# A change to a kernel

A Trainium2 kernel in raw Bass. Each change is traced through the code before it is run; then its result is given, and at the end why.

## The inputs

From the reference program:

~~~python
kernel_name = 'mk_xattn_seq_d2_seqx_r8_3dee25'
~~~

The reference program's inputs, by name, type and shape:

~~~text
x: float32 [2, 512, 128]
ctx_1024: float32 [2, 77, 128]
L0_xattn_ln1_g: float32 [128]
L0_xattn_ln1_b: float32 [128]
L0_xattn_ln2_g: float32 [128]
L0_xattn_ln2_b: float32 [128]
L0_xattn_ln3_g: float32 [128]
L0_xattn_ln3_b: float32 [128]
L0_xattn_a1_wq: float32 [128, 128]
L0_xattn_a1_wk: float32 [128, 128]
L0_xattn_a1_wv: float32 [128, 128]
L0_xattn_a1_wo: float32 [128, 128]
L0_xattn_a1_bo: float32 [128]
L0_xattn_a2_wq: float32 [128, 128]
L0_xattn_a2_wk: float32 [128, 128]
L0_xattn_a2_wv: float32 [128, 128]
L0_xattn_a2_wo: float32 [128, 128]
L0_xattn_a2_bo: float32 [128]
L0_xattn_ff_w1: float32 [128, 1024]
L0_xattn_ff_b1: float32 [1024]
L0_xattn_ff_w2: float32 [512, 128]
L0_xattn_ff_b2: float32 [128]
L0_xattn_d_q1: float32 [1]
L0_xattn_d_k1: float32 [1]
L0_xattn_d_v1: float32 [1]
L0_xattn_d_w1: float32 [1]
L0_xattn_d_q2: float32 [1]
L0_xattn_d_k2: float32 [1]
L0_xattn_d_v2: float32 [1]
L0_xattn_d_w2: float32 [1]
L1_xattn_W_qkv: float32 [128, 384]
L1_xattn_W_self_out: float32 [128, 128]
L1_xattn_W_q: float32 [128, 128]
L1_xattn_W_kv: float32 [128, 256]
L1_xattn_W_cross_out: float32 [128, 128]
L1_xattn_W1: float32 [128, 512]
L1_xattn_b1: float32 [512]
L1_xattn_W2: float32 [512, 128]
L1_xattn_b2: float32 [128]
L1_xattn_ln1_scale: float32 [128]
L1_xattn_ln1_bias: float32 [128]
L1_xattn_ln2_scale: float32 [128]
L1_xattn_ln2_bias: float32 [128]
L1_xattn_ln3_scale: float32 [128]
L1_xattn_ln3_bias: float32 [128]
~~~

## The kernel

This version passes the check below. Parts that the changes do not touch are left out, as marked.

~~~python
import struct
from contextlib import ExitStack
import concourse.bass as bass
from concourse import mybir
F32 = mybir.dt.float32
BF16 = mybir.dt.bfloat16
FP16 = mybir.dt.float16
ALU = mybir.AluOpType
ACT = mybir.ActivationFunctionType
AX = mybir.AxisListType
P = 128
B, N, M = 2, 512, 77
H, DH = 16, 8
# ... lines 14 to 16 left out
NC = F2 // P
# ... lines 18 to 20 left out
RND = 1.5 * 2.0 ** 23
# ... lines 22 to 34 left out
VROWS = len(LN_NAMES) + F1 // P + F2 // P
# ... lines 36 to 43 left out
def build(nc, ins, out, stop=99):
    ctx = ExitStack()
    with ctx:
        def sb(name, shape, dt=F32):
            return ctx.enter_context(nc.sbuf_tensor(name, shape, dt))
        def sem(name):
            return ctx.enter_context(nc.semaphore(name))
# ... lines 51 to 58 left out
        ident = sb("ident", [P, P])
# ... lines 60 to 63 left out
        headmask = sb("headmask", [P, H])
        ones_row = sb("ones_row", [1, P])
        scal_row = sb("scal_row", [1, 8])
        scal = sb("scal", [P, 8])
        rscal = sb("rscal", [P, 8])
        lgs = sb("lgs", [P, 2])
        ods = sb("ods", [P, 2])
        vrows = sb("vrows", [VROWS, P])
        cols = sb("cols", [P, VROWS])
# ... lines 73 to 80 left out
        ctx_tok = sb("ctx_tok", [M, B, P])
        ctxT = sb("ctxT", [P, B * M])
        qt = sb("qt", [P, N])
        qt2 = sb("qt2", [P, N])
        wqk = qt2[:, 0:2 * P]
        qi = sb("qi", [P, B * N], BF16)
        ki = sb("ki", [P, B * N], BF16)
        vi = sb("vi", [P, B * NB * P], BF16)
        q_st = sb("q_st", [ROWS, B * H * N], BF16)
        k_st = sb("k_st", [P, B * H * N], BF16)
# ... lines 91 to 102 left out
        k2T = sb("k2T", [P, B * M], BF16)
        k2bd = sb("k2bd", [P, B, H, M], BF16)
        v2i = sb("v2i", [M, B, P], BF16)
        kT1 = sb("kT1", [P, B * M])
        k1bd = sb("k1bd", [P, B, H, M])
        v1x = sb("v1x", [M, B * H * VE + 32])
        xs, xn, *xpr = (arena[:, k * H * M:(k + 1) * H * M].rearrange("p (h m) -> p h m", h=H)
                        for k in range(4))
        x16 = sb("x16", [P, H, M], FP16)
# ... lines 112 to 115 left out
        xpT1 = sb("xpT1", [M, H * P])
# ... lines 117 to 121 left out
        v1 = sb("v1", [P, B * NB * H * VE + 32])
        ox = sb("ox", [P, N])
        nm = sb("nm", [P, B, NB * H])
        nm_r = sb("nm_r", [P, 2, NB * H])
        nmp = sb("nmp", [P, NB, PARTS, H], BF16)
        nmT = sb("nmT", [PARTS * H, N], BF16)
        pt1 = arena[:].rearrange("p (r g n) -> p r g n", r=2, g=GH)
        gact = sb("gact", [P, 2, N])
        gact_flat = gact[:].rearrange("p a n -> p (a n)")
        gg = arena[:, GH * HW:GH * HW + NC * B * N].rearrange("p (c n) -> p c n", c=NC)
        ps = ctx.enter_context(nc.psum_tensor("ps", [P, 8, N], F32))
        scr_q = nc.dram_tensor("scr_q", [B, PARTS, P, N], BF16, kind="Internal").ap()
        scr_k = nc.dram_tensor("scr_k", [B, 2 * PARTS - 1, P, N], BF16, kind="Internal").ap()
        scr_m = nc.dram_tensor("scr_m", [B, PARTS * H, N], BF16, kind="Internal").ap()
        ld = {n: sem("ld_" + n) for n in ["x0", "x1", "ln1", "rows", "scal", "w_a1", "w_ctx", "w_a2", "wo", "ctx", "bias", "ff", "l1a", "l1b"]}
        k_ident, k_head, k_rest = (sem("k_" + n) for n in ["ident", "head", "rest"])
        consts_dve = sem("consts_dve")
        cols_ps = sem("cols_ps")
        cols_all = sem("cols_all")
        ln_chain, ln_var, ln_rstd, ln_xhat, ln_T, ln_out = (sem("ln_" + n) for n in
# ... lines 142 to 156 stand in the diff
            ["scores", "max", "sub", "exp", "chain", "norm", "16", "T", "evac", "pv"])
        y_scores, y_max, y_sub, y_exp, y_T, y_evac, y_pv, y_ox, y_oT, y_rec, y_norm = (sem("y_" + n) for n in
            ["scores", "max", "sub", "exp", "T", "evac", "pv", "ox", "oT", "rec", "norm"])
        f_mm, f_act, f_mul, f_out, g_mm, g_act, g_out = (sem("f_" + n) for n in
            ["mm", "act", "mul", "out", "mm1", "act1", "out1"])
        s_hi, s_r, s_mid, s_lo, s_v, s_rows, y_q, s_w = (sem("s_" + n) for n in
            ["hi", "r", "mid", "lo", "v", "rows", "yq", "w"])
        s_scr, k_scr = ([sem(n + str(b)) for b in range(B)] for n in ["s_scr", "k_scr"])
        s_stk = {n + str(b): sem("s_stk_" + n + str(b)) for n in "qk" for b in range(B)}
        m_scores, m_max, m_chain, m_parts, m_T, m_Ts, m_scr, m_row = (sem("m_" + n) for n in
            ["scores", "max", "chain", "parts", "T", "Ts", "scr", "row"])
        p_scores, p_exp, p_pv, p_ox, p_T, p_rec, p_norm = (sem("p_" + n) for n in
            ["scores", "exp", "pv", "ox", "T", "rec", "norm"])
        stored = sem("stored")
        block = ctx.enter_context(nc.Block())
        def tok(b):
            return slice(NB * b, NB * b + NB)
        def feat(b):
            return slice(N * b, N * b + N)
        def glue_banks(stage, b):
            if stage == 1:
                return 6 + b, 6 + b
            if stage == 4 and b == 1:
                return 7, 7
            return 4 * b, 4 * b + 1
# ... lines 182 to 186 left out
        def _(sp):
            xv = ins["x"].rearrange("b (n p) d -> p (b n) d", p=P)
            def row(n, r):
                return sp.dma_start(vrows[r:r + 1, :], ins[n].rearrange("(a n) -> a n", a=1))
# ... lines 191 to 196 left out
            for r in range(2, len(LN_NAMES)):
                row(LN_NAMES[r], r).then_inc(ld["rows"], 16)
            sp.dma_start(vrows[COL_B1_0:COL_B1_1, :], ins["L0_xattn_ff_b1"].rearrange("(a n) -> a n", n=P))\
                .then_inc(ld["rows"], 16)
            sp.dma_start(vrows[COL_B1_1:VROWS, :], ins["L1_xattn_b1"].rearrange("(a n) -> a n", n=P))\
                .then_inc(ld["rows"], 16)
            for n in BIASES:
                sp.dma_start(bias_bc[n][:], ins[n].partition_broadcast(P)).then_inc(ld["bias"], 16)
# ... lines 205 to 214 left out
            for b in range(B if stop > 2 else 0):
# ... lines 216 to 228 left out
                for u in range(PARTS):
                    at = NSH + PARTS * u * DH
                    sp.dma_start(k_st[at:at + PARTS * DH, b * H * N:(b + 1) * H * N],
# ... lines 232 to 244 left out
        def _(pool):
            pool.memset(ident[:], 0.0).then_inc(k_ident, 1)
            pool.memset(neghalf[:], -0.5).then_inc(k_ident, 1)
            pool.memset(ones_row[:], 1.0).then_inc(k_ident, 1)
            pool.wait_ge(k_ident, 3)
            pool.affine_select(out=ident[:], in_=ident[:], compare_op=ALU.not_equal, fill=1.0, base=0,
                               pattern=[[-1, P]], channel_multiplier=1).then_inc(k_ident, 1)
            pool.memset(headmask[:], 1.0).then_inc(k_head, 1)
            pool.wait_ge(k_head, 1)
            pool.affine_select(out=headmask[:], in_=headmask[:], compare_op=ALU.is_ge, fill=0.0, base=0,
                               pattern=[[-DH, H]], channel_multiplier=1).then_inc(k_head, 1)
            pool.wait_ge(k_head, 2)
            pool.affine_select(out=headmask[:], in_=headmask[:], compare_op=ALU.is_ge, fill=0.0, base=DH - 1,
                               pattern=[[DH, H]], channel_multiplier=-1).then_inc(k_head, 1)
# ... lines 259 to 262 left out
            def quantise(i, r, j):
                u = 2 * i + j
                pool.wait_ge(a_rec, u + 1)
                if not (isinstance(i, int) and i < 1):
                    pool.wait_ge(a_quant, u - 1)
                pool.nop(nofuse=True)
                pool.tensor_scalar(prec[:, j, :], rsum[:, j, :], rscal[:, 3:4], None, ALU.mult).then_inc(a_scaled, 1)
                pool.wait_ge(a_scaled, u + 1)
                if not (isinstance(i, int) and i < 2):
                    pool.wait_ge(a_T, u - 3)
                pool.nop(nofuse=True)
                for q in range(2):
                    w = pool.tensor_scalar(p16[:, r, j, q, :], pexp[:, j, q, :], prec[:, j, q:q + 1], H16,
                                           ALU.mult, ALU.add)
                w.then_inc(a_quant, 1)
            rstd_of(0)
            rstd_of(1)
            pool.memset(v1x[:], 1.0).then_inc(k_rest, 1)
            pool.memset(mask_qk[:], 0.0).then_inc(k_rest, 1)
            pool.memset(mask_kq[:], 0.0).then_inc(k_rest, 1)
            pool.wait_ge(k_ident, 4)
            pool.tensor_copy(ident16[:], ident[:]).then_inc(k_rest, 1)
            pool.tensor_copy(identb[:], ident[:]).then_inc(k_rest, 1)
            pool.wait_ge(k_rest, 5)
            pool.affine_select(out=mask_qk[:], in_=mask_qk[:], compare_op=ALU.is_ge, fill=-BIG, base=0,
                               pattern=[[-1, P]], channel_multiplier=1).then_inc(k_rest, 1)
            pool.affine_select(out=mask_kq[:], in_=mask_kq[:], compare_op=ALU.is_ge, fill=-BIG, base=0,
# ... lines 290 to 304 stand in the diff
                    quantise(i, i, j)
            def quantise_heads(first, last):
                with pool.Fori(first, last) as k:
                    for r in range(2):
                        for j in range(2):
                            quantise(2 * k + r, r, j)
            quantise_heads(1, 11)
            rstd_of(2)
            quantise_heads(11, B * H // 2)
            def normalise(v, r):
                pool.wait_ge(x_chain, 3 * v + 3)
                if not (isinstance(v, int) and v == 0):
                    pool.wait_ge(x_16, v)
                pool.nop(nofuse=True)
                pool.tensor_tensor(xn, xpr[r], xrec[:, r, :].unsqueeze(2).to_broadcast([P, H, M]), ALU.mult)\
                    .then_inc(x_norm, 1)
            normalise(0, 0)
            rstd_of(3)
            normalise(1, 1)
            with pool.Fori(1, NB) as k:
                normalise(2 * k, 0)
                normalise(2 * k + 1, 1)
            if stop < 2:
                return
            rstd_of(4)
# ... lines 330 to 336 stand in the diff
            if stop < 3:
                return
            rstd_of(6)
            rstd_of(7)
            pool.wait_ge(c_kv1, 3)
            block_diagonal(kT1, k1bd)
            if stop < 4:
                return
            rstd_of(8)
            rstd_of(9)
            if stop < 5:
                return
            rstd_of(10)
            rstd_of(11)
        @block.scalar
        def _(act):
            for k, n in enumerate(SCALARS):
                act.dma_start(scal_row[0:1, k:k + 1], ins[n].rearrange("(a n) -> a n", a=1)).then_inc(ld["scal"], 16)
            act.dma_start(ctx_tok[:], ins["ctx_1024"].rearrange("b m d -> m b d")).then_inc(ld["ctx"], 16)
            for n in SQUARE[5:7]:
                act.dma_start(wsq[n][:], ins[n]).then_inc(ld["w_ctx"], 16)
            act.dma_start(wkv[:], ins["L1_xattn_W_kv"]).then_inc(ld["w_ctx"], 16)
            def norm_out(g):
# ... lines 360 to 366 stand in the diff
            def out_T(g):
# ... lines 368 to 383 stand in the diff
                if not (isinstance(i, int) and i == 0):
                    act.wait_ge(a_quant, u - 1)
                for q in range(2):
                    nc.scalar.activation(pexp[:, j, q, :], ps[:, 2 * j + q, :], ACT.Exp,
                                         bias=nbias[:, j, q:q + 1], scale=lgs[:, 0:1],
                                         accum_out=psums[:, j, q:q + 1]).then_inc(a_exp, 1)
            def mask_k1(i):
                nc.scalar.activation(k_st[:, bass.ds((H + i) * N, N)], ki[:, feat(1)], ACT.Copy,
# ... lines 392 to 398 stand in the diff
                    exps(i, j)
                mask_k1(i)
            def exp_rest(first, last):
                with act.Fori(first, last) as i:
                    for j in range(2):
                        exps(i, j)
            exp_rest(H, 20)
# ... lines 406 to 412 stand in the diff
                    act.wait_ge(x_norm, v - 1)
                nc.scalar.activation(xpr[r], xs, ACT.Exp, scale=lgs[:, 1:2]).then_inc(x_exp, 1)
            def cross_16(v):
                act.wait_ge(x_norm, v + 1)
                if not (isinstance(v, int) and v == 0):
                    act.wait_ge(x_T, v)
                nc.scalar.activation(x16[:], xn, ACT.Copy, bias=H16).then_inc(x_16, 1)
            cross_exp(0, 0)
            out_T(1)
            cross_exp(1, 1)
            cross_16(0)
            cross_exp(2, 0)
# ... lines 425 to 430 stand in the diff
                cross_16(2 * k - 1)
                cross_exp(2 * k + 1, 1)
                cross_16(2 * k)
            out_T(2)
            cross_16(B * NB - 1)
            norm_out(4)
            out_T(3)
            for b in range(B):
                for c in range(NC):
                    n = NC * b + c
                    act.wait_ge(f_mm, n + 1)
                    if n >= 2:
                        act.wait_ge(f_mul, n - 1)
                    nc.scalar.activation(gact[:, c % 2, :], ps[:, 4 * b + 2 * (c % 2), :], ACT.Gelu,
                                         bias=cols[:, COL_B1_0 + NC + c:COL_B1_0 + NC + c + 1]).then_inc(f_act, 1)
                if b == 0:
                    norm_out(5)
            for b in range(B):
                norm_out(6 + b)
                for w, dst in enumerate([qp[b], kp[b]]):
                    act.wait_ge(proj_done, 8 + 3 * b + w + 1)
                    nc.scalar.activation(dst[:, 0, :], ps[:, 4 * b + 1 + w, :], ACT.Copy).then_inc(s_hi, 1)
                for w, dst in enumerate([qp[b], kp[b]]):
                    act.wait_ge(s_r, 2 * b + w + 1)
                    nc.scalar.activation(dst[:, 1, :], res[:, w, :], ACT.Copy).then_inc(s_mid, 1)
            def shift_rows(b):
# ... lines 457 to 459 left out
                nc.scalar.activation(nmT[:], ps[0:PARTS * H, 0, :].bitcast(BF16)[:, 0:N], ACT.Copy).then_inc(m_Ts, 1)
            def exp_T(i, g, group, r):
# ... lines 462 to 464 left out
                nc.scalar.activation(pt1[:, r, g, 0:N], ps[:, 2, :], ACT.Exp, scale=SCALE).then_inc(p_exp, 1)
                act.wait_ge(p_scores, 3 * i + 2)
                nc.scalar.activation(pt1[:, r, g, N:2 * N], ps[:, 3, :], ACT.Exp, scale=SCALE).then_inc(p_exp, 1)
                act.wait_ge(p_scores, 3 * i + 3)
                nc.scalar.activation(pt1[:, r, g, 2 * N:HW], ps[:, 4, 0:N // 2], ACT.Exp, scale=SCALE)\
                    .then_inc(p_exp, 1)
            def copy_out(group, r):
# ... lines 472 to 474 left out
                nc.scalar.activation(ox[:], ps[:, 5 + r, :], ACT.Copy).then_inc(p_ox, 1)
            def exp_heads(group, r, first=0, last=GH):
                for g in range(first, last):
# ... lines 478 to 480 left out
            def copy_q(b):
                act.wait_ge(proj_done, 14 + b + 1)
                nc.scalar.activation(gact[:, b, :], ps[:, glue_banks(4, b)[1], :], ACT.Copy).then_inc(y_q, 1)
# ... lines 484 to 487 left out
            exp_heads(3, 1, last=1)
            shift_rows(1)
            exp_heads(3, 1, first=1)
            exp_heads(4, 0)
            exp_heads(5, 1, last=1)
            out_T(4)
            exp_heads(5, 1, first=1)
            exp_heads(6, 0, last=2)
            norm_out(8)
            exp_heads(6, 0, first=2)
# ... lines 498 to 503 left out
            def cross1_exp(v, r):
# ... lines 505 to 507 left out
                nc.scalar.activation(xpr[r], xs, ACT.Exp, scale=SCALE).then_inc(y_exp, 1)
            def cross1_copy(v):
                if not (isinstance(v, int) and v == 0):
                    act.wait_ge(y_pv, v)
                for k in range(4):
                    act.wait_ge(y_T, 4 * v + k + 1)
                    nc.scalar.activation(xpT1[:, GH * k * P:GH * (k + 1) * P], ps[0:M, 4 + k % 2, :], ACT.Copy)\
                        .then_inc(y_evac, 1)
            def cross1_ox(v):
# ... lines 517 to 519 left out
                nc.scalar.activation(ox[:], ps[:, 6, :], ACT.Copy).then_inc(y_ox, 1)
# ... lines 521 to 543 left out
            def relu(b):
                for c in range(NC):
                    act.wait_ge(g_mm, NC * b + c + 1)
                    nc.scalar.activation(gg[:, c, feat(b)], ps[:, 4 * b + c, :], ACT.Relu,
                                         bias=cols[:, COL_B1_1 + c:COL_B1_1 + c + 1]).then_inc(g_act, 1)
# ... lines 549 to 553 left out
        def _(pe):
            mm = nc.tensor.matmul
            def norm_T(g):
                b = g % B
                pe.wait_ge(ln_xhat, g + 1)
                for n in range(NB):
                    t = pe.transpose(ps[:, glue_banks(g // B, b)[0], n * P:(n + 1) * P], xhat[:, NB * b + n, :], ident[:])
                t.then_inc(ln_T, 1)
            def project(b, bank, w):
                return mm(ps[:, bank, :], w, nT[:, feat(b)], start=True, stop=True)
            def project_tok(b, bank, w):
                for n in range(NB):
                    t = mm(ps[:, bank, n * P:(n + 1) * P], nT[:, N * b + n * P:N * b + (n + 1) * P], w,
                           start=True, stop=True)
                return t
            def out_T(g):
                b = g % B
                if g < 4:
                    pe.wait_ge(o_tok, g + 1)
                elif g < 6:
                    pe.wait_ge(p_norm, GH * (b + 1))
                else:
                    pe.wait_ge(y_norm, NB * (b + 1))
                for n in range(NB):
                    t = pe.transpose(ps[:, glue_banks(after_attention(g), b)[0], n * P:(n + 1) * P], otok[:, b, n * P:(n + 1) * P], ident[:])
                t.then_inc(o_T, 1)
            def out_proj(g, w):
                b = g % B
                pe.wait_ge(o_Ts, g + 1)
                for n in range(NB):
                    t = mm(ps[:, glue_banks(after_attention(g), b)[1], n * P:(n + 1) * P], oT[:, N * b + n * P:N * b + (n + 1) * P], w,
                           start=True, stop=True)
# ... lines 586 to 595 stand in the diff
                pe.wait_ge(ln_out, b + 1)
                if b == 1:
                    pe.wait_ge(consts_dve, 2)
                project(b, 4 * b + 1, wsq[SQUARE[0]][:]).then_inc(proj_done, 1)
                project(b, 4 * b + 2, wsq[SQUARE[1]][:]).then_inc(proj_done, 1)
                project_tok(b, 4 * b + 3, wsq[SQUARE[2]][:]).then_inc(proj_done, 1)
            pe.wait_ge(ld["ctx"], 16)
            for b in range(B):
                t = pe.transpose(ps[:, 4, M * b:M * b + M], ctx_tok[:, b, :], ident[0:M, 0:M])
            t.then_inc(ctx_T, 1)
            pe.wait_ge(ld["w_ctx"], 48)
            pe.wait_ge(ctx_Ts, 1)
            mm(ps[:, 4, 0:B * M], wsq[SQUARE[5]][:], ctxT[:], start=True, stop=True)
            for b in range(B):
                t = mm(ps[0:M, 4, 256 + b * P:256 + (b + 1) * P], ctxT[:, b * M:(b + 1) * M], wsq[SQUARE[6]][:],
                       start=True, stop=True)
            t.then_inc(c_ready, 1)
            pe.wait_ge(ld["rows"], 16 * len(LN_NAMES))
            pe.transpose(ps[:, 0, 160:160 + VROWS], vrows[:], ident[0:VROWS, 0:VROWS])
            mm(ps[:, 0, 0:B * M], wkv[:, 0:P], ctxT[:], start=True, stop=True)
            for b in range(B):
                t = mm(ps[0:M, 0, 256 + b * P:256 + (b + 1) * P], ctxT[:, b * M:(b + 1) * M], wkv[:, P:2 * P],
                       start=True, stop=True)
            t.then_inc(cols_all, 1)
            def scores(u):
                i, j = u // 2, u % 2
                b = i // H
                if i < H:
                    pe.wait_ge(a_mask, i + 1)
                else:
                    pe.wait_ge(a_mask1, i - H + 1)
                for q in range(2):
# ... lines 628 to 630 left out
                    mm(ps[:, 2 * j + q, :], qi[:, at:at + P], k_st[:, i * N:(i + 1) * N],
                       start=True, stop=True).then_inc(a_scores, 1)
            def transposes(u):
                i, j = u // 2, u % 2
                pe.wait_ge(a_quant, u + 1)
                if u >= 2:
                    pe.wait_ge(a_evac, u - 1)
                for q in range(2):
                    for k in range(NB):
                        at = (q * NB + k) * P
                        t = pe.transpose(bank16(4 + j)[:, at:at + P], p16[:, i % 2, j, q, k * P:(k + 1) * P],
                                         ident16[:])
                t.then_inc(a_T, 1)
            def pv(u):
                i, j = u // 2, u % 2
                b, h = i // H, i % H
                pe.wait_ge(a_evac, u + 1)
                for q in range(2):
                    for k in range(NB):
                        at = (2 * j + q) * P + h * DH
                        w = (NB * b + k) * P + h * DH
# ... lines 652 to 658 stand in the diff
                pe.wait_ge(ld["w_a2"], 16)
                pe.wait_ge(ln_out, 2 + b + 1)
                project(b, glue_banks(1, b)[1], wsq[SQUARE[4]][:]).then_inc(proj_done, 1)
            def cross_scores(v):
                if v:
                    pe.wait_ge(x_sub, v)
                for k in range(4):
                    t = mm(ps[:, k, 0:GH * M], qi[:, v * P:(v + 1) * P],
                           k2bd[:, v // NB, 4 * k:4 * k + 4, :], start=True, stop=True)
                t.then_inc(x_scores, 1)
            def cross_T(v):
                pe.wait_ge(x_16, v + 1)
                if v:
                    pe.wait_ge(x_evac, v)
                for h in range(H):
                    t = pe.transpose(bank16(4 + h // 8)[0:M, (h % 8) * P:(h % 8 + 1) * P], x16[:, h, :], ident16[:])
                t.then_inc(x_T, 1)
            def cross_pv(v):
                pe.wait_ge(x_evac, v + 1)
                for h in range(H):
                    at = (v % NB) * P + h * DH
                    t = mm(ps[:, 6 + v // NB, at:at + DH], xpT[:, h * P:(h + 1) * P],
                           v2i[:, v // NB, h * DH:(h + 1) * DH], start=True, stop=True)
                t.then_inc(x_pv, 1)
            UNITS = 2 * B * H
            for u in range(UNITS + 4):
# ... lines 685 to 692 stand in the diff
                    pv(u - 4)
                if u == 38:
                    pe.wait_ge(ld["wo"], 32)
                    out_T(0)
                if u == 40:
                    out_proj(0, wsq[SQUARE[3]][:])
                if u == 49:
                    norm_T(2)
                if u == 53:
                    project_q0(0)
# ... lines 703 to 715 stand in the diff
                    out_proj(1, wsq[SQUARE[3]][:])
                if v >= 3:
                    cross_pv(v - 3)
                if v == B * NB:
                    pe.wait_ge(x_sub, B * NB)
                    out_T(2)
                if 2 <= v < B * NB + 2:
                    cross_T(v - 2)
                if v == 2:
                    norm_T(3)
                if v == 3:
                    project_q0(1)
                if v == B * NB:
                    out_proj(2, wsq[SQUARE[7]][:])
                if v == B * NB + 1:
                    norm_T(4)
            pe.wait_ge(ld["ff"], 32)
            def first_product(b, chunks):
                pe.wait_ge(ln_out, 4 + b + 1)
                for c in chunks:
# ... lines 736 to 738 left out
                    mm(ps[:, 4 * b + 2 * (c % 2), :], ffw1[:, F2 + c * P:F2 + (c + 1) * P], nT[:, feat(b)],
                       start=True, stop=True)
                    mm(ps[:, 4 * b + 2 * (c % 2) + 1, :], ffw1[:, c * P:(c + 1) * P], nT[:, feat(b)],
                       start=True, stop=True).then_inc(f_mm, 1)
            def second_product(b, w):
                for n in range(NB):
                    for c in range(NC):
                        t = mm(ps[:, 4 * b, n * P:(n + 1) * P], gg[:, c, N * b + n * P:N * b + (n + 1) * P], w[:, c, :],
# ... lines 747 to 758 left out
            norm_T(5)
# ... lines 760 to 762 left out
            norm_T(6)
# ... lines 764 to 767 left out
            norm_T(7)
            project_qkv(1)
            def max_scores(i, blocks):
                for q in blocks:
# ... lines 772 to 775 left out
                    mm(ps[:, bank, 0:n], q_st[:, i * N + q * P:i * N + n], k_st[0:ROWS, i * N:i * N + n],
                       start=True, stop=False)
                    mm(ps[:, bank, q * P:n], identb[:], mask_qk[:], start=False, stop=True).then_inc(m_scores, 1)
# ... lines 779 to 784 left out
            def project_q(b):
                pe.wait_ge(ln_out, 8 + b + 1)
                project(b, glue_banks(4, b)[1], wsq[SQUARE[9]][:]).then_inc(proj_done, 1)
            def scores_T(i, blocks):
                for k in blocks:
# ... lines 790 to 793 left out
                    mm(ps[:, bank, at:at + n], k_st[0:ROWS, i * N + k * P:i * N + (k + 1) * P],
                       q_st[:, i * N + k * P:(i + 1) * N], start=True, stop=False)
                    t = mm(ps[:, bank, at:at + P], identb[:], mask_kq[:], start=False, stop=True)
                    if k != 1:
                        t.then_inc(p_scores, 1)
            def pv1(group):
# ... lines 800 to 803 left out
                for k in range(NB):
                    for g in range(GH):
                        w = (NB * b + k) * H * VE + ((group % GH) * GH + g) * VE
                        t = mm(ps[32 * g:32 * g + 32, 5 + r, k * P:N], v1[:, w:w + 32],
# ... lines 808 to 810 left out
            def out_T1(group):
# ... lines 812 to 814 left out
                for q in range(NB):
                    t = pe.transpose(ps[:, 7, q * P:(q + 1) * P], ox[:, q * P:(q + 1) * P], ident[:])
# ... lines 817 to 834 left out
            for i in range(B * H):
# ... lines 836 to 853 left out
                if i == H + 8:
                    norm_T(8)
# ... lines 856 to 861 left out
            def cross1_scores(v):
                if v:
                    pe.wait_ge(y_sub, v)
                for k in range(4):
                    t = mm(ps[:, k, 0:GH * M], gact[:, v // NB, (v % NB) * P:(v % NB + 1) * P],
                           k1bd[:, v // NB, 4 * k:4 * k + 4, :], start=True, stop=True)
                t.then_inc(y_scores, 1)
            def cross1_T(v):
                pe.wait_ge(y_exp, v + 1)
                for k in range(4):
                    if v or k >= 2:
                        pe.wait_ge(y_evac, 4 * v + k - 1)
                    for g in range(GH):
                        t = pe.transpose(ps[0:M, 4 + k % 2, g * P:(g + 1) * P], xpr[v % 2][:, GH * k + g, :], ident[:])
                    t.then_inc(y_T, 1)
            def cross1_pv(v):
# ... lines 878 to 880 left out
                for k in range(4):
                    for g in range(GH):
                        h = 4 * k + g
                        w = ((v // NB) * H + h) * VE
                        t = mm(ps[32 * g:32 * g + 32, 6, k * P:(k + 1) * P], v1x[:, w:w + 32],
# ... lines 886 to 888 left out
            def cross1_oT(v):
# ... lines 890 to 894 left out
                for k in range(4):
                    t = pe.transpose(ps[:, 7, k * P:(k + 1) * P], ox[:, k * P:(k + 1) * P], ident[:])
                t.then_inc(y_oT, 1)
            pe.wait_ge(c_bd, 4)
            pe.wait_ge(y_q, 1)
            for v in range(B * NB + 3):
# ... lines 901 to 914 left out
                if v == 1:
                    norm_T(9)
# ... lines 917 to 921 left out
                if v == B * NB + 1:
                    norm_T(10)
            if stop < 5:
                return
            def first_product1(b):
                pe.wait_ge(ln_out, 10 + b + 1)
                for c in range(NC):
                    mm(ps[:, 4 * b + c, :], w1[:, c * P:(c + 1) * P], nT[:, feat(b)], start=True, stop=True)\
                        .then_inc(g_mm, 1)
            pe.wait_ge(ld["l1b"], 32)
            first_product1(0)
            out_T(7)
            out_proj(7, wsq[SQUARE[10]][:])
            pe.wait_ge(g_act, NC)
            second_product(0, w2).then_inc(g_out, 1)
            norm_T(11)
            first_product1(1)
            pe.wait_ge(g_act, 2 * NC)
            second_product(1, w2).then_inc(g_out, 1)
        @block.vector
        def _(dve):
            link_count = [0]
# ... lines 944 to 952 stand in the diff
                                               op0=ALU.mult, op1=ALU.mult).then_inc(consts_dve, 1)
                tt(ods[:], sv[:, 2, :], sv[:, 3, :], ALU.mult).then_inc(consts_dve, 1)
                dve.wait_ge(consts_dve, 5)
            def norm_stats(g, eps):
                b = g % B
                if g < B:
                    dve.wait_ge(ld["x%d" % b], 16)
                else:
                    dve.wait_ge(res_ready, g - B + 1)
                for n in range(NB):
                    t = nc.vector.bn_stats(stats[:, NB * b + n, :], x[:, NB * b + n, :])
                t.then_inc(ln_chain, 1)
                dve.wait_ge(ln_chain, 2 * g + 1)
                for n in range(NB):
                    t = nc.vector.bn_aggr(mv[:, NB * b + n, :], stats[:, NB * b + n, :])
                t.then_inc(ln_chain, 1)
                dve.wait_ge(ln_chain, 2 * g + 2)
                ts(vareps[:, tok(b)], mv[:, tok(b), 1], eps, None, ALU.add).then_inc(ln_var, 1)
            def norm_apply(g):
                b = g % B
                dve.wait_ge(ln_rstd, g + 1)
                for n in range(NB):
# ... lines 975 to 988 stand in the diff
                dve.wait_ge(ln_xhat, norms)
                bc = bias_bc[name][:].unsqueeze(1).to_broadcast([P, NB, P])
# ... lines 991 to 1008 stand in the diff
            def row_max(i, j):
                dve.wait_ge(a_scores, 4 * i + 2 * j + 2)
                nc.vector.tensor_reduce(nmax[:, j, :], ps[:, 2 * j:2 * j + 2, :], AX.X, ALU.max, negate=True)\
                    .then_inc(a_max, 1)
            def row_bias(i, j):
                dve.wait_ge(a_max, 2 * i + j + 1)
                if not (isinstance(i, int) and i == 0):
                    dve.wait_ge(a_exp, 4 * i + 2 * j - 2)
                ts(nbias[:, j, :], nmax[:, j, :], lgs[:, 0:1], None, ALU.mult).then_inc(a_bias, 1)
            def row_rec(i, j):
                dve.wait_ge(a_exp, 4 * i + 2 * j + 2)
                if not (isinstance(i, int) and i == 0):
                    dve.wait_ge(a_scaled, 2 * i + j - 1)
                nc.vector.reciprocal(rsum[:, j, :], psums[:, j, :]).then_inc(a_rec, 1)
            def evacuate(i, j):
                dve.wait_ge(a_T, 2 * i + j + 1)
                if not (isinstance(i, int) and i == 0):
                    dve.wait_ge(a_pv, 2 * i + j - 1)
                ts(pT[:, j], bank16(4 + j), H16, 255.0, ALU.subtract, ALU.min).then_inc(a_evac, 1)
            def step(i, full=True):
                row_max(i, 0)
                row_rec(i - 1, 1)
                row_bias(i, 0)
                if full:
                    evacuate(i - 2, 1)
                row_max(i, 1)
                row_rec(i, 0)
                row_bias(i, 1)
                evacuate(i - 1, 0)
            row_max(0, 0)
            row_bias(0, 0)
            row_max(0, 1)
            row_rec(0, 0)
            row_bias(0, 1)
            step(1, False)
            step(2)
            def steps(first, last):
                with dve.Fori(first, last) as i:
                    step(i)
            def output0(b, stage):
# ... lines 1049 to 1055 stand in the diff
            steps(19, 21)
            dve.wait_ge(o_wo, 1)
            residual(0, ps[:, 6, :])
            norm_stats(2, EPS0)
            steps(21, 24)
            norm_apply(2)
            add_bias(0, BIASES[1], 3, 3)
            steps(24, 28)
            quantise_q0(0)
            steps(28, B * H)
            row_rec(B * H - 1, 1)
            evacuate(B * H - 2, 1)
            evacuate(B * H - 1, 0)
            evacuate(B * H - 1, 1)
            s_view = ps[:, 0:4, 0:4 * M].rearrange("p k (h m) -> p k h m", h=4)
            def heads4(t):
                return t.rearrange("p (k h) m -> p k h m", k=4)
            def bc(t):
                return t[:].rearrange("p (k h) -> p k h", k=4).unsqueeze(3).to_broadcast([P, 4, 4, M])
            def shifted(v, scores_sem, max_sem, exp_sem, sub_sem):
# ... lines 1076 to 1081 left out
                tt(heads4(xs), s_view, bc(xmax), ALU.subtract).then_inc(sub_sem, 1)
            def cross_rec(v, r):
# ... lines 1084 to 1086 left out
                ts(xtmp[:], xsum[:], scal[:, 7:8], None, ALU.mult).then_inc(x_chain, 1)
# ... lines 1088 to 1091 left out
            def cross_evac(v):
# ... lines 1093 to 1095 left out
                ts(xpT.rearrange("m (k n) -> m k n", k=2), ps[0:M, 4:6, :].bitcast(FP16), H16, 255.0,
                   ALU.subtract, ALU.min).then_inc(x_evac, 1)
# ... lines 1098 to 1128 left out
            def gate(b, c):
                dve.wait_ge(f_act, NC * b + c + 1)
                nc.vector.scalar_tensor_tensor(out=gg[:, c, feat(b)], in0=ps[:, 4 * b + 2 * (c % 2) + 1, :],
                                               scalar=cols[:, COL_B1_0 + c:COL_B1_0 + c + 1],
                                               in1=gact[:, c % 2, :], op0=ALU.add, op1=ALU.mult).then_inc(f_mul, 1)
            def split(b):
                for w, dst in enumerate([qp[b], kp[b]]):
# ... lines 1136 to 1138 left out
                    tt(res[:, w, :], ps[:, 4 * b + 1 + w, :], dst[:, 0, :], ALU.subtract).then_inc(s_r, 1)
                for w, dst in enumerate([qp[b], kp[b]]):
                    dve.wait_ge(s_mid, 2 * b + w + 1)
                    tt(dst[:, 2, :], res[:, w, :], dst[:, 1, :], ALU.subtract).then_inc(s_lo, 1)
# ... lines 1143 to 1176 left out
            def shift_parts(b):
                src = nm[:, b].rearrange("p (q h) -> p q h", q=NB)
# ... lines 1179 to 1182 left out
                nc.vector.tensor_copy(nmp[:, :, 0, :], src).then_inc(m_chain, 1)
                dve.wait_ge(m_chain, 3 * b + 1)
                tt(r, src, nmp[:, :, 0, :], ALU.subtract).then_inc(m_chain, 1)
# ... lines 1186 to 1188 left out
                tt(nmp[:, :, 2, :], r, nmp[:, :, 1, :], ALU.subtract).then_inc(m_parts, 1)
            o4 = ps[:, 7, :].rearrange("p (q g e) -> p q g e", q=4, e=32)
            grec4 = grec[:].rearrange("p (q g) -> p q g", q=4)
            def group_out(group, b):
# ... lines 1193 to 1195 left out
                dst = otok[:, b, :].rearrange("p (q r) -> p q r", q=NB)
                at = (group - b * GH) * GH * DH
                tt(dst[:, :, bass.ds(at, GH * DH)].rearrange("p q (g e) -> p q g e", e=DH), o4[:, :, :, 0:DH],
                   grec4.unsqueeze(3).to_broadcast([P, NB, GH, DH]), ALU.mult).then_inc(p_norm, 1)
# ... lines 1200 to 1220 left out
            def cross1_out(v):
# ... lines 1222 to 1224 left out
                tt(oflat[:, bass.ds(v * P, P)].rearrange("p (k g e) -> p k g e", k=4, e=DH), o4[:, :, :, 0:DH],
                   grec4.unsqueeze(3).to_broadcast([P, 4, GH, DH]), ALU.mult).then_inc(y_norm, 1)
# ... lines 1227 to 1277 left out
~~~

## The check

Each version is built for the chip and then run in the instruction-level simulator with its race detector on. The run must end, and the outputs must be finite and agree with the reference within bounds. A version can fail by a data race, a semaphore race, a deadlock, NaN or inf, wrong values, a read of memory that it has not written, or a refusal by the build. The simulator fills memory that was never written with NaN and refuses most reads of bytes that still belong to an earlier tile.

## Change 1, to the kernel above

~~~diff
--- before.py
+++ after.py
@@ -142,15 +142,14 @@
                                                             ["chain", "var", "rstd", "xhat", "T", "out"])
         res_ready = sem("res_ready")
         proj_done = sem("proj_done")
-        qchain = sem("qchain")
-        quantised = sem("quantised")
+        qchain, qclip, q_int = (sem(n) for n in ["qchain", "qclip", "q_int"])
         a_mask = sem("a_mask")
         a_mask1 = sem("a_mask1")
         a_scaled = sem("a_scaled")
         a_scores, a_bias, a_max, a_exp, a_rec, a_rchain, a_quant, a_T, a_evac, a_pv = (sem("a_" + n) for n in
             ["scores", "bias", "max", "exp", "rec", "rchain", "quant", "T", "evac", "pv"])
         o_tok, o_T, o_Ts, o_wo = (sem("o_" + n) for n in ["tok", "T", "Ts", "wo"])
-        c_ready, c_kv, c_kv1, c_bd, c_dve = (sem("c_" + n) for n in ["ready", "kv", "kv1", "bd", "dve"])
+        c_ready, c_kv1, c_bd, c_dve = (sem("c_" + n) for n in ["ready", "kv1", "bd", "dve"])
         ctx_T = sem("ctx_T")
         ctx_Ts = sem("ctx_Ts")
         x_scores, x_max, x_sub, x_exp, x_chain, x_norm, x_16, x_T, x_evac, x_pv = (sem("x_" + n) for n in
@@ -290,15 +289,12 @@
                                pattern=[[1, P]], channel_multiplier=-1).then_inc(k_rest, 1)
             pool.memset(v1[:], 1.0).then_inc(k_rest, 1)
             pool.wait_ge(k_head, 3)
-            pool.wait_ge(quantised, 2)
-            for h in range(H):
-                pool.tensor_scalar(k_st[:, h * N:(h + 1) * N], ki[:, feat(0)], headmask[:, h:h + 1], None, ALU.mult)\
-                    .then_inc(a_mask, 1)
             def block_diagonal(src, dst):
                 for b in range(B):
                     pool.tensor_tensor(dst[:, b], src[:, b * M:(b + 1) * M].unsqueeze(1).to_broadcast([P, H, M]),
                                        headmask[:].unsqueeze(2).to_broadcast([P, H, M]), ALU.mult).then_inc(c_bd, 1)
-            pool.wait_ge(c_kv, 1)
+            pool.wait_ge(k_head, 3)
+            pool.wait_ge(q_int, 7)
             block_diagonal(k2T, k2bd)
             for i in range(2):
                 for j in range(2):
@@ -330,7 +326,7 @@
             rstd_of(5)
             pool.memset(q_st[:].bitcast(F32), 0.0).then_inc(s_rows, 1)
             pool.wait_ge(ld["l1a"], 16 * 4)
-            pool.wait_ge(quantised, 8)
+            pool.wait_ge(q_int, 10)
             pool.tensor_copy(wqk.rearrange("p (w d h) -> p w d h", w=2, d=DH),
                              wqkv[:, 0:2 * P].rearrange("p (w h d) -> p w d h", w=2, d=DH)).then_inc(s_w, 1)
             pool.memset(k_st[0:NSH, :].bitcast(F32), ONES2).then_inc(s_rows, 1)
@@ -360,7 +356,7 @@
                 s, b = g // B, g % B
                 act.wait_ge(ln_T, g + 1)
                 if g == 0:
-                    act.wait_ge(consts_dve, 2)
+                    act.wait_ge(consts_dve, 1)
                 nc.scalar.activation(nT[:, feat(b)], ps[:, glue_banks(s, b)[0], :], ACT.Identity,
                                      bias=cols[:, 2 * s + 1:2 * s + 2], scale=cols[:, 2 * s:2 * s + 1])\
                     .then_inc(ln_out, 1)
@@ -368,16 +364,37 @@
                 b = g % B
                 act.wait_ge(o_T, g + 1)
                 nc.scalar.activation(oT[:, feat(b)], ps[:, glue_banks(after_attention(g), b)[0], :], ACT.Copy).then_inc(o_Ts, 1)
+            def integers(n, dst, rows=P, width=N):
+                act.wait_ge(qclip, n)
+                nc.scalar.activation(dst, qt2[0:rows, 0:width], ACT.Copy, bias=-RND).then_inc(q_int, 1)
             norm_out(0)
             norm_out(1)
+            integers(1, qi[:, feat(0)])
+            integers(2, ki[:, feat(0)])
+            integers(3, vi[:, feat(0)])
+            act.wait_ge(k_head, 3)
+            act.wait_ge(q_int, 2)
+            def mask_k0(first, last):
+                for h in range(first, last):
+                    nc.scalar.activation(k_st[:, h * N:(h + 1) * N], ki[:, feat(0)], ACT.Copy,
+                                         scale=headmask[:, h:h + 1]).then_inc(a_mask, 1)
+            mask_k0(0, 1)
+            integers(4, qi[:, feat(1)])
             act.wait_ge(ctx_T, 1)
             nc.scalar.activation(ctxT[:], ps[:, 4, 0:B * M], ACT.Copy).then_inc(ctx_Ts, 1)
+            mask_k0(1, 2)
+            integers(5, ki[:, feat(1)])
+            mask_k0(2, 3)
+            integers(6, vi[:, feat(1)])
             act.wait_ge(cols_all, 1)
-            act.wait_ge(k_rest, 8)
             nc.scalar.activation(cols[:, 2:VROWS], ps[:, 0, 162:160 + VROWS], ACT.Copy).then_inc(c_kv1, 1)
             nc.scalar.activation(kT1[:], ps[:, 0, 0:B * M], ACT.Copy).then_inc(c_kv1, 1)
+            act.wait_ge(k_rest, 8)
             nc.scalar.activation(v1x[:, 0:B * H * VE].rearrange("m (r e) -> m r e", e=VE)[:, :, 0:DH],
                                  ps[0:M, 0, 256:512].rearrange("m (r e) -> m r e", e=DH), ACT.Copy).then_inc(c_kv1, 1)
+            integers(7, k2T[:], width=B * M)
+            integers(8, v2i[:].rearrange("m b n -> m (b n)"), rows=M, width=B * P)
+            mask_k0(3, H)
             def exps(i, j):
                 u = 2 * i + j
                 act.wait_ge(a_bias, u + 1)
@@ -392,7 +409,6 @@
                                      scale=headmask[:, bass.ds(i, 1)]).then_inc(a_mask1, 1)
             for j in range(2):
                 exps(0, j)
-            act.wait_ge(quantised, 5)
             mask_k1(0)
             with act.Fori(1, H) as i:
                 for j in range(2):
@@ -406,7 +422,9 @@
             out_T(0)
             exp_rest(20, 26)
             norm_out(2)
-            exp_rest(26, B * H)
+            exp_rest(26, 28)
+            integers(9, qi[:, feat(0)])
+            exp_rest(28, B * H)
             def cross_exp(v, r):
                 act.wait_ge(x_sub, v + 1)
                 if not (isinstance(v, int) and v < 2):
@@ -425,6 +443,7 @@
             cross_16(1)
             norm_out(3)
             cross_exp(3, 1)
+            integers(10, qi[:, feat(1)])
             cross_16(2)
             with act.Fori(2, NB) as k:
                 cross_exp(2 * k, 0)
@@ -586,10 +605,10 @@
                 t.then_inc(o_wo, 1)
             pe.wait_ge(k_ident, 4)
             pe.wait_ge(ld["ln1"], 32)
+            pe.transpose(ps[:, 5, 0:2], vrows[0:2, :], ident[0:2, 0:2]).then_inc(cols_ps, 1)
+            norm_T(0)
             pe.wait_ge(ld["scal"], 16 * 8)
-            pe.transpose(ps[:, 5, 0:2], vrows[0:2, :], ident[0:2, 0:2])
-            mm(ps[:, 5, 64:72], ones_row[:], scal_row[:], start=True, stop=True).then_inc(cols_ps, 1)
-            norm_T(0)
+            mm(ps[:, 6, 0:8], ones_row[:], scal_row[:], start=True, stop=True).then_inc(cols_ps, 1)
             norm_T(1)
             pe.wait_ge(ld["w_a1"], 48)
             for b in range(B):
@@ -652,7 +671,7 @@
                         t = mm(ps[:, 6 + b, at:at + DH], pT[:, j, q, k, :], vi[:, w:w + DH],
                                start=(k == 0), stop=(k == NB - 1))
                 t.then_inc(a_pv, 1)
-            pe.wait_ge(quantised, 3)
+            pe.wait_ge(q_int, 3)
             pe.wait_ge(c_kv1, 3)
             pe.wait_ge(k_rest, 8)
             def project_q0(b):
@@ -685,8 +704,7 @@
                 if u < UNITS:
                     scores(u)
                 if u == 3:
-                    pe.wait_ge(quantised, 6)
-                    pe.wait_ge(c_kv, 2)
+                    pe.wait_ge(q_int, 8)
                 if 3 <= u < UNITS + 3:
                     transposes(u - 3)
                 if u >= 4:
@@ -703,13 +721,13 @@
                 if u == UNITS + 2:
                     pe.wait_ge(a_exp, 2 * UNITS)
                     pe.wait_ge(c_bd, 2)
-                    pe.wait_ge(quantised, 7)
+                    pe.wait_ge(q_int, 9)
                     cross_scores(0)
             out_T(1)
             pe.wait_ge(a_evac, UNITS)
             for v in range(1, B * NB + 3):
                 if v == NB:
-                    pe.wait_ge(quantised, 8)
+                    pe.wait_ge(q_int, 10)
                 if v < B * NB:
                     cross_scores(v)
                 if v == 1:
@@ -944,9 +962,8 @@
             ts, tt = nc.vector.tensor_scalar, nc.vector.tensor_tensor
             sv = scal[:].rearrange("p (l k) -> p k l", l=2)
             def constants():
-                dve.wait_ge(cols_ps, 1)
-                nc.vector.tensor_copy(cols[:, 0:2], ps[:, 5, 0:2]).then_inc(consts_dve, 1)
-                nc.vector.tensor_copy(scal[:], ps[:, 5, 64:72]).then_inc(consts_dve, 1)
+                dve.wait_ge(cols_ps, 2)
+                nc.vector.tensor_copy(scal[:], ps[:, 6, 0:8]).then_inc(consts_dve, 1)
                 dve.wait_ge(consts_dve, 2)
                 nc.vector.reciprocal(rscal[:], scal[:]).then_inc(consts_dve, 1)
                 nc.vector.scalar_tensor_tensor(out=lgs[:], in0=sv[:, 0, :], scalar=SCALE, in1=sv[:, 1, :],
@@ -975,14 +992,15 @@
                     k = NB * b + n
                     t = ts(xhat[:, k, :], x[:, k, :], mv[:, k, 0:1], rstd[:, k:k + 1], ALU.subtract, ALU.mult)
                 t.then_inc(ln_xhat, 1)
-            def quantise(src, dst, r, rows, n):
+            def quantise(src, r, rows, n):
+                if link_count[0]:
+                    dve.wait_ge(qclip, link_count[0])
                 ts(qt[0:rows, 0:n], src, r, RND, ALU.mult, ALU.add).then_inc(qchain, 1)
+                dve.wait_ge(qchain, link_count[0] + 1)
+                if link_count[0]:
+                    dve.wait_ge(q_int, link_count[0])
+                ts(qt2[0:rows, 0:n], qt[0:rows, 0:n], RND - 128.0, RND + 127.0, ALU.max, ALU.min).then_inc(qclip, 1)
                 link_count[0] += 1
-                dve.wait_ge(qchain, link_count[0])
-                ts(qt2[0:rows, 0:n], qt[0:rows, 0:n], RND - 128.0, RND + 127.0, ALU.max, ALU.min).then_inc(qchain, 1)
-                link_count[0] += 1
-                dve.wait_ge(qchain, link_count[0])
-                return ts(dst, qt2[0:rows, 0:n], RND, None, ALU.subtract)
             def residual(b, bank_view):
                 return tt(x[:, tok(b), :], bank_view, x[:, tok(b), :], ALU.add).then_inc(res_ready, 1)
             def add_bias(b, name, norms, count):
@@ -991,18 +1009,19 @@
                 tt(x[:, tok(b), :], x[:, tok(b), :], bc, ALU.add).then_inc(c_dve, 1)
                 dve.wait_ge(c_dve, count)
             norm_stats(0, EPS0)
-            constants()
+            dve.wait_ge(cols_ps, 1)
+            nc.vector.tensor_copy(cols[:, 0:2], ps[:, 5, 0:2]).then_inc(consts_dve, 1)
             norm_apply(0)
             norm_stats(1, EPS0)
+            constants()
             norm_apply(1)
             for b in range(B):
-                for k, dst in enumerate([qi[:, feat(b)], ki[:, feat(b)], vi[:, feat(b)]]):
+                for k in range(3):
                     dve.wait_ge(proj_done, 3 * b + k + 1)
-                    quantise(ps[:, 4 * b + 1 + k, :], dst, rscal[:, k:k + 1], P, N).then_inc(quantised, 1)
+                    quantise(ps[:, 4 * b + 1 + k, :], rscal[:, k:k + 1], P, N)
             dve.wait_ge(c_ready, 1)
-            quantise(ps[:, 4, 0:B * M], k2T[:], rscal[:, 5:6], P, B * M).then_inc(c_kv, 1)
-            quantise(ps[0:M, 4, 256:512], v2i[:].rearrange("m b n -> m (b n)"), rscal[0:M, 6:7], M, B * P)\
-                .then_inc(c_kv, 1)
+            quantise(ps[:, 4, 0:B * M], rscal[:, 5:6], P, B * M)
+            quantise(ps[0:M, 4, 256:512], rscal[0:M, 6:7], M, B * P)
             dve.wait_ge(ld["bias"], 16 * len(BIASES))
             add_bias(0, BIASES[0], 1, 1)
             add_bias(1, BIASES[0], 2, 2)
@@ -1049,7 +1068,7 @@
                 ts(otok[:, b, :], ps[:, 6 + b, :], ods[:, stage:stage + 1], None, ALU.mult).then_inc(o_tok, 1)
             def quantise_q0(b):
                 dve.wait_ge(proj_done, 6 + b + 1)
-                quantise(ps[:, glue_banks(1, b)[1], :], qi[:, feat(b)], rscal[:, 4:5], P, N).then_inc(quantised, 1)
+                quantise(ps[:, glue_banks(1, b)[1], :], rscal[:, 4:5], P, N)
             steps(3, 19)
             dve.wait_ge(a_pv, 2 * H)
             output0(0, 0)
~~~

### Trace

1. Hunks in order.
   - Semaphores: `quantised` and `c_kv` go, `qclip` and `q_int` come.
   - Pool: the `k_st` masks go, and `block_diagonal(k2T, ...)` waits `q_int` 7. The `wqk` copy waits `q_int` 10.
   - ACT: `norm_out(0)` waits `consts_dve` 1. `integers(n, ...)` reads `qt2` and writes `qi`, `ki`, `vi`, `k2T`, `v2i`. `mask_k0` writes `k_st`. The `k_rest` 8 wait moves down two lines, and the wait of 5 before `mask_k1(0)` goes. `integers(9)` and `integers(10)` are placed later.
   - PE: the scalar broadcast moves to bank 6, after `norm_T(0)`. Waits become `q_int` 3, 8, 9, 10.
   - DVE: the `cols` copy moves out of `constants`, which runs later. `quantise` ends at `qt2`.

2. Startup. PE transposes `vrows[0:2]` into bank 5 (`cols_ps` 1), runs `norm_T(0)` into bank 0, writes bank 6 (`cols_ps` 2), then runs `norm_T(1)` into bank 4. DVE waits 1, copies `cols` (`consts_dve` 1), runs `norm_apply(0)` and `norm_stats(1)`, waits 2, copies `scal` (`consts_dve` 2), then reaches 5. Could these two engines lock? `norm_T(0)` needs `ln_xhat` 1, which needs only `cols_ps` 1, already posted before it. `norm_T(1)` needs `ln_xhat` 2, after `constants`, whose `cols_ps` 2 precedes `norm_T(1)`. There is no cycle. `ones_row` is covered by `k_ident` 4, and `scal_row` by `ld["scal"]` 128.

3. Banks 5 and 6 are written again by the b=1 projections (banks 5, 6, 7). PE runs `pe.wait_ge(consts_dve, 2)` first. Value 2 is the `scal` copy out of bank 6 and follows the `cols` copy out of bank 5 on the same FIFO engine. The b=0 projections use banks 1 to 3. ACT needs only `cols[:, 0:2]` for `norm_out(0)`, and value 1 is exactly that copy. No bank conflict appears.

4. The quantise chain on DVE, with c = `link_count`. For c=0: write `qt`, `qchain` 1, write `qt2`, `qclip` 1. For c=1: wait `qclip` 1 (old `qt` read done), write `qt`, wait `qchain` 2, wait `q_int` 1 (ACT has read `qt2`), write `qt2`, `qclip` 2. For c=7: waits are 7, 8, 7, giving `qclip` 8. For c=9: waits are 9, 10, 9, giving `qclip` 10. ACT's `integers(n)` waits `qclip` n and posts `q_int` n in order. Each buffer's RAW and WAR has its semaphore, and each semaphore has one producing engine.

5. Is `integers` legal and exact? It is ACT SBUF to SBUF, Copy with an immediate bias, as `cross_16` does with `H16`. The Trainium skill's ScalarE page states one fused fp32 multiply-add, so `qt2 - RND` gives integers from -128 to 127 exactly, and bf16 holds them. Shapes: `k2T` is 128 by 154; the flattened `v2i` is 77 by 256; both fit within `qt2`'s 512 columns.

6. Could ACT's early order deadlock? Integers 1 to 3 need the b=0 projections only. `integers(4)` needs the b=1 projection and precedes the `ctxT` copy; PE has issued that projection before it transposes `ctx_tok`, so it does not depend on `ctx_Ts`. PE then waits `ctx_Ts` 1, which follows `q_int` 4. Numbers 5 and 6 need proj_done 5 and 6 only. `cols_all` follows `ctx_Ts` on PE. `k_rest` 8 comes from Pool: three memsets, two copies, two selects and the `v1` memset total 8, all before Pool's `q_int` wait. Number 7 needs `c_ready`, posted after `ctx_Ts`. The chain ends.

7. The `k_rest` 8 move leaves the `cols` and `kT1` copies ahead of it. Those read bank 0 after `cols_all` and write no Pool-memset buffer shown. The `v1x` write, which follows Pool's memset of `v1x`, is still behind the wait.

8. Masks. `mask_k0` reads `ki[:, feat(0)]`, written by ACT itself in `integers(2)`. The Trainium skill says a same-engine read after write is not made safe by program order; `act.wait_ge(q_int, 2)` supplies the wait, and `k_head` 3 covers `headmask`. Increments sum to 1+1+1+13 = 16 = H, matching PE's `a_mask` i+1.

9. `mask_k1(0)` reads `ki[:, feat(1)]` from `integers(5)`, and its direct wait was removed. Does anything still order it? ACT passed `exps(0, j)`, which waits `a_bias` 1. DVE posts `a_bias` after its eighth `quantise`, where it waited `q_int` 7, so the write numbered 5 had completed. The relation is transitive through DVE and closes.

10. PE entry to scores. `q_int` 3 implies DVE finished reading banks 1 to 3 and `qi`, `ki`, `vi` for b=0 are written; `c_kv1` 3 frees bank 0. At u=3, `q_int` 8 implies banks 4 to 7 are consumed before `transposes(0)` (bank 4) and `pv(0)` (bank 6). Scores for b=1 start at u=32, after `q_int` 8 covered `qi` b=1. `v2i` is likewise covered for `cross_pv`.

11. `integers(9)` sits after `exp_rest(26, 28)`. DVE calls `quantise_q0(0)` after `steps(24, 28)`. Step 27 needs exponentials of i=27 half 0 at most, issued before `integers(9)`. PE's `project_q0(0)` at u=53 needs `norm_out(2)`, issued before i=26 on ACT. The WAR on `qi[:, feat(0)]` (last read at i=15) runs through `proj_done` 7 and `qclip` 9. PE takes `q_int` 9 only at u=66.

12. `integers(10)` follows `cross_exp(3, 1)`. The DVE call site of `quantise_q0(1)` is left out. Could it lie behind something needing `cross_16(2)`? Only `cross_evac(2)` and later consume that, through `cross_T(2)` at v=4, which PE reaches after its wait of 10. In the passing code that same PE wait was on `quantised` 8, so the DVE call already had to precede `cross_evac(2)` and `shifted(4)`. `project_q0(1)` at v=3 needs `norm_out(3)` and, through `cross_T(1)` ahead of it on PE, x_16 2, both earlier on ACT. No cycle is added.

13. Pool's `wqk` copy overwrites `qt2`. The last reader is now ACT in `integers(10)`, and `pool.wait_ge(q_int, 10)` names exactly that completion. The `k_st` memset follows the same wait; its PE readers preceded `proj_done` 8. The `k2T` read on Pool waits `q_int` 7, its own writer.

14. Printed uses of both removed names are all replaced; semaphore count is unchanged and no buffer grows. The riskiest new access is `mask_k1(0)` reading ACT's own `ki` write without a direct wait, closed by DVE's `q_int` 7 wait before `a_bias`. Next is the `qt2` reuse, closed by `dve.wait_ge(q_int, link_count[0])`. No fault stands, so the forecast is a pass.

Verdict before the run: it passes the check (chance of passing: 91 in 100).

### Result

The version passed the check.

## Why change 1 passed

A near version failed with a data race:

~~~text
RaceCondition: Single-core race (core 0)
WRITE(qt) without proper synchronization with prior op READ(qt) which is DVE instruction #33, but this WRITE is only synchronized with DVE instructions through #32.
Prior Instruction I-4649 : DVE TensorScalarPtr wait:S[qchain]>=1 out=[dt.float32@qt2_set:[[512, 128], [1, 512]]] in=[dt.float32@qt_set:[[512, 128], [1, 512]], 12582784, 12583039] op0=AluOpType.max reverse0=False op1=AluOpType.min reverse1=False apply_transpose=False is_tensor_scalar_addr=False is_scalar_tensor_tensor=False is_tensor_tensor_scan=False negate_second_output=False  update:S[qclip]++1
[cut]
~~~

From that version to this one:

~~~diff
--- before.py
+++ after.py
@@ -994,4 +994,6 @@
                 t.then_inc(ln_xhat, 1)
             def quantise(src, r, rows, n):
+                if link_count[0]:
+                    dve.wait_ge(qclip, link_count[0])
                 ts(qt[0:rows, 0:n], src, r, RND, ALU.mult, ALU.add).then_inc(qchain, 1)
                 dve.wait_ge(qchain, link_count[0] + 1)
~~~

The easiest place to break was the reuse of `qt` on DVE. The old `quantise` waited on `qchain` after its clip into `qt2`, and so before the next write of `qt`. The new clip increments `qclip` instead, so `qchain` no longer covers its read of `qt`. From the second call on, `dve.wait_ge(qclip, link_count[0])` stands before the write and supplies that order.

The near version lacks this wait. Its message names the prior reader: the max/min clip from `qt` to `qt2`, DVE #33, waiting `qchain` 1 and incrementing `qclip`. The new WRITE of `qt`, likely the first operation of the second `quantise`, was ordered only through DVE #32. The `q_int` wait could not help, since it comes after that write.

The rule is the checker's, from the message: queue order on DVE does not order a write after an earlier read. The skill page measures same-engine read-after-write and states nothing equal for this write-after-read, so the near version's effect on a chip is not run.

`qt2` is kept by `dve.wait_ge(q_int, link_count[0])`, after ACT has read it.

The trace in hindsight. The forecast was right. Step 4 decided it: "wait `qclip` 1 (old `qt` read done)". Three steps overstate with "only", without harm.
Step 2: "needs only `cols_ps` 1"; `norm_apply(0)` also waits `ln_rstd` 1, and `norm_stats(0, EPS0)` waits `ld["x0"]`.
Step 6: "need proj_done 5 and 6 only"; `qclip` 5 and 6 also wait `q_int` 4 and 5. Likewise "need the b=0 projections only": `qclip` 2 and 3 wait `q_int` 1 and 2.
Step 12: "Only `cross_evac(2)` and later consume that"; Pool's `normalise(3, 1)` also waits `x_16` 3. That step rested on a left-out call site; the pass settles in the simulator its deadlock doubt and step 9's transitive order. Step 14 named the removed wait and `qt2` as riskiest, not `qt`.

To carry over. When a change moves the last operation of a DVE scratch chain to another engine and gives the remaining reader a new semaphore, check that the next write of the scratch buffer stands behind a wait on that reader's new semaphore, a wait that implies it, or an explicit drain.
